# A change to a kernel

A Trainium2 kernel in raw Bass. Each change is traced through the code before it is run; then its result is given, and at the end why.

## The inputs

From the reference program:

~~~python
kernel_name = 'mk_conv_preact_d2_conv_nchw64_c01b0d'
~~~

The reference program's inputs, by name, type and shape:

~~~text
x: float32 [4, 64, 256, 256]
L0_conv_w_hidden: float32 [384, 64]
L0_conv_b_hidden: float32 [384]
L0_conv_w_dw: float32 [384, 3, 3]
L0_conv_b_dw: float32 [384]
L0_conv_w_proj: float32 [64, 128]
L0_conv_b_proj: float32 [64]
L0_conv_ln_w: float32 [128]
L0_conv_ln_b: float32 [128]
L1_conv_w_reduce: float32 [64, 64]
L1_conv_b_reduce: float32 [64]
L1_conv_bn_gamma: float32 [64]
L1_conv_bn_beta: float32 [64]
L1_conv_w_span: float32 [9, 64]
L1_conv_b_span: float32 [9]
L1_conv_w_conv2: float32 [64, 64, 3, 3]
L1_conv_b_conv2: float32 [64]
~~~

## The kernel

This version passes the check below. Parts that the changes do not touch are left out, as marked.

~~~python
from contextlib import ExitStack
import numpy as np
import concourse.bass as bass
from concourse import mybir
ALU = mybir.AluOpType
ACT = mybir.ActivationFunctionType
AX_X = mybir.AxisListType.X
F32 = mybir.dt.float32
F16 = mybir.dt.float16
BF16 = mybir.dt.bfloat16
EXP_AND_LN = 6
RMAX = bass.bass_isa.ReduceOp.max
P = 128
C = 64
W = 256
WP = W + 2
PATCH = 8
R = 8
KQ = 4 * C
KV = KQ + P
# ... lines 21 to 25 left out
GCOL = 64
ORDER = [0, 2, 1, 3]
TAPS = [(dr, dc) for dr in (-1, 0, 1) for dc in (-1, 0, 1)]
def strips_of_layer1(strips):
    return (strips + 1 + 3) // 4 * 4
def build_program(nc, A, NI, S):
    NS = NI * S
    ROWS = NS * R
# ... lines 34 to 42 stand in the diff
        def sb(name, shape, dt=F32):
            return ctx.enter_context(nc.sbuf_tensor(name, shape, dt))
        def sem(name):
            return ctx.enter_context(nc.semaphore(name))
        bank_pair = [ctx.enter_context(nc.psum_tensor(f"banks{i}", [P, 2, 512], F32)) for i in range(4)]
        bank = [bank_pair[i // 2][:, i % 2, :] for i in range(8)]
        gn_scale = sb("gn_scale", [P, 2, NI])
        gn_bias = sb("gn_bias", [P, 2, NI])
        pair_avg = sb("pair_avg", [P, P])
        bn_alpha = sb("bn_alpha", [P, 1])
        bn_shift = sb("bn_shift", [P, 1])
# ... lines 54 to 57 left out
        inv_wscale = sb("inv_wscale", [P, 1])
        dft = sb("dft", [P, P])
        idft = sb("idft", [P, P])
        imag_sign = sb("imag_sign", [P, 2])
        mean_w = sb("mean_w", [P, P])
        ln_wb = sb("ln_wb", [P, 2])
        proj_w = sb("proj_w", [P, C])
# ... lines 65 to 70 stand in the diff
                return ph.enter_context(nc.sbuf_tensor(name, shape, dt))
            wh = tsb("wh", [P, KV])
            w_dw = tsb("w_dw", [P, 9, KV])
            w_all = tsb("w_all", [P, 9, KV])
# ... lines 75 to 83 left out
            step = ph.enter_context(nc.semaphore("weight_step"))
            maxed = ph.enter_context(nc.semaphore("weight_max"))
            zeroed = ph.enter_context(nc.semaphore("zeros_made"))
            stored = ph.enter_context(nc.semaphore("zeros_stored"))
# ... lines 88 to 90 left out
            blk = ph.enter_context(nc.Block())
            loads = [(wh[:, 0:KQ], "wh"), (w_dw[:, :, 0:KQ], "w_dw"), (bh[:, 0:KQ], "b_hidden_rows"),
                     (bdw[:, 0:KQ], "w_dw_rows"), (bd[:, 0:KQ], "b_dw_rows"),
# ... lines 94 to 100 stand in the diff
                    sp.dma_start(v_rows.rearrange("k p -> p k"), A["v_vecs"]).then_inc(turned, 16)
                for dst, name in loads:
                    sp.dma_start(dst, A[name]).then_inc(loaded, 16)
# ... lines 104 to 106 left out
                for part in range(2):
# ... lines 108 to 111 left out
                sp.wait_ge(zeroed, 1)
                sp.dma_start(y1[:, 0:R, :], zrow[:, 0:R, :]).then_inc(stored, 16)
                n = 16
                for r0 in range(R + ROWS, Y1R, 18):
                    k = min(18, Y1R - r0)
                    sp.dma_start(y1[:, r0:r0 + k, :], zrow[:, 0:k, :]).then_inc(stored, 16)
# ... lines 118 to 120 left out
            def _(pool):
                for t in (bh, bdw, bd):
                    last = nc.gpsimd.memset(t[:, KQ:KV], 0.0)
                last.then_inc(v_cleared, 1)
                nc.gpsimd.memset(zrow[:], 0.0).then_inc(zeroed, 1)
# ... lines 126 to 128 left out
            def _(v):
                count = [0]
                def then(ins):
                    count[0] += 1
                    ins.then_inc(step, 1)
                    v.wait_ge(step, count[0])
                v.wait_ge(loaded, 16 * len(loads))
# ... lines 136 to 141 stand in the diff
                then(v.tensor_tensor(btap[:], btap[:], bd[:], ALU.add))
                then(v.scalar_tensor_tensor(w_dw[:], w_all[:], -1.0, w_all[:], ALU.mult, ALU.max))
                then(v.tensor_reduce(wmax[:, 0:1], w_dw[:].rearrange("p t o -> p (t o)"), AX_X, ALU.max))
                then(v.scalar_tensor_tensor(bh[:], btap[:], -1.0, btap[:], ALU.mult, ALU.max))
# ... lines 146 to 165 left out
        def group_norm_params(blk_sems, v, layer, mv, tmp):
            step, asked, answered, count = blk_sems
            def then(ins):
                count[0] += 1
                ins.then_inc(step, 1)
                v.wait_ge(step, count[0])
# ... lines 172 to 189 left out
        with ExitStack() as ph:
            CH = 2 * R
            NC = ROWS // (2 * CH)
            PER = NC // NI
            NST = CH * W // 512
            xc = ph.enter_context(nc.sbuf_tensor("xc", [P, 2, CH * W], F32))
            st = ph.enter_context(nc.sbuf_tensor("st", [P, NC, NST * 6], F32))
            mv = ph.enter_context(nc.sbuf_tensor("mv", [P, NI, 2], F32))
# ... lines 198 to 200 left out
            step = ph.enter_context(nc.semaphore("gn0_step"))
            asked = ph.enter_context(nc.semaphore("gn0_asked"))
            answered = ph.enter_context(nc.semaphore("gn0_answered"))
# ... lines 204 to 250 left out
            def tsb(name, shape, dt=F32):
                return ph.enter_context(nc.sbuf_tensor(name, shape, dt))
            def tsem(name):
                return ph.enter_context(nc.semaphore(name))
# ... lines 255 to 285 left out
            par_ready = tsem("par_ready")
# ... lines 287 to 336 left out
                def store(row, b):
                    for h in range(2):
                        sp.dma_start(y1[:, bass.ds(row, R), 2 * GCOL * h:2 * GCOL * h + 2 * GCOL],
                                     ys[b][C * h:C * h + C]).then_inc(y_stored[b], 16)
# ... lines 341 to 412 left out
                def conv(b, out, tile):
                    n = 0
                    def one(src, dc, w):
                        nonlocal n
                        px = src[:, 16 * tile + dc + 1:16 * tile + dc + 17, :].rearrange("p c r -> p (c r)")
                        r = pe.matmul(out, px, w, start=n == 0, stop=n == 13)
                        n += 1
                        return r
                    for t, (dr, dc) in enumerate(TAPS):
                        one(hi_lo[b][dr + 1], dc, w_hi[:, t, 0:KQ])
                    for j, dc in enumerate((-1, 0, 1)):
                        one(hi_pair[b], dc, w_lo_pair[:, j, 0:KQ])
                    one(hi_side[b], -1, w_lo_one[:, 0, 0:KQ])
                    return one(hi_ind[b], 0, w_lo_one[:, 1, 0:KQ])
# ... lines 427 to 507 left out
                def high_parts(s):
                    act.wait_ge(xn_masked, s + 1)
                    act.copy(hi_all[:, 1:W + 1, :], xn[:]).then_inc(hi_made, 1)
# ... lines 511 to 571 left out
                def params(s, b):
                    if not isinstance(s, int) or s >= 2:
                        v.wait_ge(xn_masked, s - 1)
                    v.tensor_copy(par[b][:], tab0[:, bass.ds(s, 1), :].rearrange("p a k -> p (a k)")).then_inc(par_ready, 1)
# ... lines 576 to 677 left out
        tab1 = sb("tab1", [P, N1 + 2, 10])
        wr = sb("wr", [P, P])
        with ExitStack() as ph:
            def tsb(name, shape, dt=F32):
                return ph.enter_context(nc.sbuf_tensor(name, shape, dt))
            def tsem(name):
                return ph.enter_context(nc.semaphore(name))
# ... lines 685 to 691 left out
            const = tsb("const", [P, NI])
            vecs = tsb("vecs", [P, 3])
            acc = tsb("acc", [P, 8])
            w_loaded = tsem("w_loaded")
# ... lines 696 to 698 left out
            step = tsem("gn1_step")
# ... lines 700 to 728 left out
            def _(pe):
# ... lines 730 to 734 left out
                def products(img, j, b, first):
                    i = img * (NQ // NI) + j
                    pe.wait_ge(y_loaded[b], i * 32 + 32)
                    for h in range(2):
# ... lines 739 to 741 left out
                        last = pe.matmul(bank[bk][:], wrs[:, img, :], yc[b][:, 2 * h:2 * h + 2, :].rearrange("p r w -> p (r w)"),
                                         start=True, stop=True)
                        last.then_inc(r_made, 1)
                for img in range(NI):
# ... lines 746 to 749 left out
                    if NQ // NI > j0:
                        with pe.Fori(j0, NQ // NI) as j:
                            for b in range(4):
                                products(img, j, b, False)
                pe.wait_ge(asked, 3)
                pe.matmul(bank[1][:, 0:2], half_avg[:], acc[:, 0:2], start=True, stop=True).then_inc(answered, 1)
            @blk.vector
            def _(v):
                PERI = 2 * NS // NI
                for i in range(NI):
# ... lines 760 to 767 stand in the diff
                last.then_inc(scaled, 1)
                with v.Fori(0, NQ) as i:
                    for b in range(4):
                        for h in range(2):
                            v.wait_ge(r_made, i * 8 + (2 * b + h + 1))
                            v.bn_stats(rst[:, bass.ds(i * 4 + b, 1), 6 * h:6 * h + 6].rearrange("p a k -> p (a k)"),
                                       bank[2 + 2 * (b % 2) + h][:]).then_inc(r_read, 1)
                v.wait_ge(r_read, 2 * NS)
                for i in range(NI):
                    last = v.bn_aggr(rmv[:, i, :], rst[:, S * i:S * i + S, :].rearrange("p a k -> p (a k)"))
# ... lines 778 to 796 left out
                for kind, src in ((0, gn_scale), (4, gn_bias)):
# ... lines 798 to 804 left out
                    then(v.memset(tab1[C:P, S:NS + 1:S, kind + 2:kind + 3], 0.0))
                    then(v.memset(tab1[0:C, S:NS + 1:S, kind + 3:kind + 4], 0.0))
        with ExitStack() as ph:
            def tsb(name, shape, dt=F32):
                return ph.enter_context(nc.sbuf_tensor(name, shape, dt))
            def tsem(name):
# ... lines 811 to 837 stand in the diff
            zeroed = tsem("zeroed1")
            par_ready = tsem("par1_ready")
            mid_normed = tsem("mid_normed")
            normed = tsem("normed")
# ... lines 842 to 874 stand in the diff
                if NB1 > 1:
                    with eng.Fori(1, NB1) as i:
                        body(i, False)
            @blk.sync
            def _(sp):
                def load_a(r, r1, b):
                    sp.dma_start(xa[b % 2][0:C], y1_by_parity[:, 1, bass.ds(r, 4), :]).then_inc(xa_loaded[b % 2], 16)
                    sp.dma_start(xa[b % 2][C:P], y1_by_parity[:, 0, bass.ds(r1, 4), :]).then_inc(xa_loaded[b % 2], 16)
                def load_b(r, b):
                    sp.dma_start(xb[b][0:C], y1_by_parity[:, 0, bass.ds(r, 5), :]).then_inc(xb_loaded[b], 16)
# ... lines 885 to 916 stand in the diff
            @blk.gpsimd
            def _(pool):
# ... lines 919 to 1149 stand in the diff
    out = {}
    m = np.arange(P)
    row, patch, col = m % 8, m // 64, m // 8 % 8
# ... lines 1153 to 1160 left out
    for f, (pt, u, w, kind) in enumerate(slots):
# ... lines 1162 to 1171 left out
    tab0 = np.ones((P, NS + 2, 6))
# ... lines 1173 to 1179 left out
    tab1 = np.zeros((P, N1 + 2, 10))
# ... lines 1181 to 1192 left out
    for part in range(2):
        for t, (dr, dc) in enumerate(TAPS):
# ... lines 1195 to 1215 left out
    NS, N1 = NI * S, strips_of_layer1(NI * S)
# ... lines 1217 to 1228 left out
    for part in range(2):
# ... lines 1230 to 1239 left out
    span, span_b, sel = np.zeros((P, P), x.dtype), np.zeros((P, 1), x.dtype), np.zeros((P, 9, P), np.float32)
    for part in (0, 64, 96):
# ... lines 1242 to 1250 left out
    for dc in range(3):
# ... lines 1252 to 1261 left out
    A, feeds = {}, {}
    for name, a in arrays.items():
        feeds[f"in_{name}_dram"] = a
        A[name] = nc.dram_tensor(f"in_{name}_dram", a.shape, mybir.dt.from_np(a.dtype), kind="ExternalInput").ap()
# ... lines 1266 to 1270 left out
~~~

## The check

Each version is built for the chip and then run in the instruction-level simulator with its race detector on. The run must end, and the outputs must be finite and agree with the reference within bounds. A version can fail by a data race, a semaphore race, a deadlock, NaN or inf, wrong values, a read of memory that it has not written, or a refusal by the build. The simulator fills memory that was never written with NaN and refuses most reads of bytes that still belong to an earlier tile.

## Change 1, to the kernel above

~~~diff
--- before.py
+++ after.py
@@ -34,9 +34,10 @@
     NG = NS * 4
     NB = NS // 2
     N1 = strips_of_layer1(NS)
-    Y1R = R * (N1 + 1) + 10
+    Y1R = R * (N1 + 2) + 10
     y1 = nc.dram_tensor("y1_scratch", (C, Y1R, W), F32, kind="Internal").ap()
     v_rows = nc.dram_tensor("v_rows_scratch", (11, P), F32, kind="Internal").ap()
+    k_stack = nc.dram_tensor("k_stack_scratch", (4, 32, 3, 256), BF16, kind="Internal").ap()
     y1_by_parity = y1.rearrange("c (r two) w -> c two r w", two=2)
     out_by_parity = A["out"].rearrange("c (r two) w -> c two r w", two=2)
     with ExitStack() as ctx:
@@ -65,6 +66,7 @@
         proj_scale = sb("proj_scale", [P, C])
         proj_shift = sb("proj_shift", [P, C])
         b_proj = sb("b_proj", [P, 1])
+        y_shift = sb("y_shift", [P, 1])
         tab0 = sb("tab0", [P, NS + 2, 6])
         with ExitStack() as ph:
             def tsb(name, shape, dt=F32):
@@ -94,7 +96,7 @@
                      (b_sel[:], "b_sel"), (ln_wb[:], "ln_wb"), (proj_w[:], "w_projT"),
                      (wh[0:C, KQ:KV], "v_hiddenT"), (wh[C:P, KQ:KV], "v_hiddenT"),
                      (dft[:], "dft"), (idft[:], "idft"), (imag_sign[:], "imag_sign"),
-                     (mean_w[:], "mean_w"), (b_proj[:], "b_proj"), (tab0[:], "tab0"), (pair_avg[:], "pair_avg")]
+                     (mean_w[:], "mean_w"), (b_proj[:], "b_proj"), (y_shift[:], "conv_b"), (tab0[:], "tab0"), (pair_avg[:], "pair_avg")]
             @blk.sync
             def _(sp):
                 with nc.allow_non_contiguous_dma(reason="eleven short rows, once"):
@@ -136,6 +138,7 @@
                 v.wait_ge(v_loaded, 16 * 7)
                 then(v.tensor_scalar(proj_scale[:], proj_w[:], ln_wb[:, 0:1], None, ALU.mult))
                 then(v.tensor_scalar(proj_shift[:], proj_w[:], ln_wb[:, 1:2], None, ALU.mult))
+                then(v.tensor_tensor(b_proj[:], b_proj[:], y_shift[:], ALU.add))
                 for t in range(9):
                     then(v.tensor_tensor(w_all[:, t, :], w_dw[:, t, :], wh[:], ALU.mult))
                 then(v.tensor_tensor(btap[:], bh[:], bdw[:], ALU.mult))
@@ -760,8 +763,12 @@
                     last = v.bn_aggr(mv[:, i, :], y_stats[:, PERI * i:PERI * i + PERI, :].rearrange("p a k -> p (a k)"))
                 last.then_inc(step, 1)
                 v.wait_ge(step, 1)
-                count = [1]
+                v.tensor_scalar(mv[:, :, 0], mv[:, :, 0], y_shift[:, 0:1], None, ALU.subtract).then_inc(step, 1)
+                v.wait_ge(step, 2)
+                count = [2]
                 then = group_norm_params((step, asked, answered, count), v, 1, mv, tmp)
+                then(v.tensor_scalar(const[:], gn_scale[:, 1, :], y_shift[:, 0:1], None, ALU.mult))
+                then(v.tensor_tensor(gn_bias[:, 1, :], gn_bias[:, 1, :], const[:], ALU.subtract))
                 v.wait_ge(w_loaded, 64)
                 for i in range(NI):
                     last = v.tensor_scalar(wrs[:, i, :], wr[:], gn_scale[:, 1, i:i + 1], None, ALU.mult)
@@ -811,27 +818,27 @@
                 return ph.enter_context(nc.semaphore(name))
             xa = [tsb(f"xa{b}", [P, 4, W]) for b in range(2)]
             xb = [tsb(f"xb{b}", [P, 5, W]) for b in range(4)]
-            x_mid = [tsb(f"x_mid{b}", [P, 4, WP]) for b in range(2)]
+            x_mid = [tsb(f"x_mid{b}", [P, 4, WP]) for b in range(4)]
             x_up = [tsb(f"x_up{b}", [P, 4, WP]) for b in range(2)]
             x_down = [tsb(f"x_down{b}", [P, 4, WP]) for b in range(2)]
             par = [tsb(f"par1_{b}", [P, 10]) for b in range(4)]
             rn = tsb("rn", [P, 1024])
             prod = [tsb(f"prod{k}", [P, 1024]) for k in range(9)]
-            inv = tsb("inv", [P, 1024])
+            part_sum = tsb("part_sum", [P, 1024])
             ab = tsb("ab", [P, 1024])
             z = [tsb(f"z{b}", [P, 5, WP]) for b in range(2)]
-            pre = tsb("pre", [P, 1024])
-            ab2 = tsb("ab2", [P, 1024])
+            ab2 = [tsb(f"ab2_{b}", [P, 1024]) for b in range(2)]
             res = [tsb(f"res{b}", [P, 1024]) for b in range(2)]
-            kern = tsb("kern", [P, 1024])
-            kern_rest = tsb("kern_rest", [P, 1024])
-            kern_parts = [tsb(f"kern_parts{b}", [P, 1024], BF16) for b in range(2)]
+            k_parts = tsb("k_parts", [P, 3, 256], BF16)
+            k_rest = tsb("k_rest", [P, 256])
+            kern_parts = [tsb(f"kern_parts{b}", [P, 512], BF16) for b in range(4)]
             sel = tsb("sel", [P, 9, P], BF16)
             sel_f = tsb("sel_f", [P, 9, P])
-            span_w = tsb("span_w", [P, P])
+            span_w = tsb("span_w", [P, 32])
             span_b = tsb("span_b", [P, 1])
             conv_w = tsb("conv_w", [P, 6, P])
             conv_b = tsb("conv_b", [P, 1])
+            neg_b = tsb("neg_b", [P, 1])
             w_loaded = tsem("w1_loaded")
             xa_loaded = [tsem(f"xa_loaded{b}") for b in range(2)]
             xb_loaded = [tsem(f"xb_loaded{b}") for b in range(4)]
@@ -842,33 +849,36 @@
             r_done = tsem("r_done")
             rn_ready = tsem("rn_ready")
             kern_made = tsem("kern_made")
-            kern_copied = tsem("kern_copied")
+            high_made = tsem("high_made")
             rest_made = tsem("rest_made")
             second_made = tsem("second_made")
-            parts_ready = tsem("parts_ready")
+            third_made = tsem("third_made")
+            parts_stored = tsem("parts_stored")
+            parts_stacked = tsem("parts_stacked")
             sel_ready = tsem("sel_ready")
             kern_done = tsem("kern_done")
             prod_ready = tsem("prod_ready")
-            half_sum = tsem("half_sum")
             pool_step = tsem("pool_step")
-            sum_step = tsem("sum_step")
+            x_step = tsem("x_step")
             exp_step = tsem("exp_step")
             log_ready = tsem("log_ready")
             z_written = tsem("z_written")
             row_copied = tsem("row_copied")
             z_ready = tsem("z_ready")
             conv_done = [tsem(f"conv_done{h}") for h in range(2)]
-            conv_copied = [tsem(f"conv_copied{h}") for h in range(2)]
             exp2_step = tsem("exp2_step")
             log2_ready = tsem("log2_ready")
-            resid_added = tsem("resid_added")
+            resid_added = [tsem(f"resid_added{h}") for h in range(2)]
             out_ready = tsem("out_ready")
             out_stored = [tsem(f"out_stored{b}") for b in range(2)]
             blk = ph.enter_context(nc.Block())
             b_kern = (bank_pair[0], bank_pair[1])
-            b_r = bank_pair[2]
-            b_c = bank_pair[3]
+            b_x = bank_pair[2]
+            b_c = (bank[6], bank[7])
+            b_r = bank[7]
             flat = lambda t: t[:].rearrange("p a b -> p (a b)")
+            by_half = lambda t: t.rearrange("p (w f) -> p w f", w=2)
+            by_row = lambda t: t.rearrange("p (r w) -> p r w", w=W)
             NB1 = N1 // 4
             def run1(eng, body):
                 body(0, True)
@@ -885,32 +895,59 @@
                     sp.dma_start(xb[b][C:P], y1_by_parity[:, 1, bass.ds(r, 5), :]).then_inc(xb_loaded[b], 16)
                 def store(r, b):
                     for h in range(2):
-                        sp.dma_start(out_by_parity[:, h, bass.ds(r, 4), :],
-                                     res[b % 2][C * h:C * h + C].rearrange("p (r w) -> p r w", w=W)).then_inc(out_stored[b % 2], 16)
+                        sp.dma_start(out_by_parity[:, h, bass.ds(r, 4), :], by_row(res[b][C * h:C * h + C]))\
+                            .then_inc(out_stored[b], 16)
+                def stack_parts(made, read):
+                    sp.wait_ge(third_made, made)
+                    if read is not None:
+                        sp.wait_ge(parts_stacked, read)
+                    sp.dma_start(k_stack.rearrange("q j p f -> (q j) p f"), k_parts[:]).then_inc(parts_stored, 16)
+                def stack_back(stored, b):
+                    sp.wait_ge(parts_stored, stored)
+                    for h in range(2):
+                        for p in range(3):
+                            sp.dma_start(by_half(kern_parts[b][C * h + 18 * p:C * h + 18 * p + 18]),
+                                         k_stack[2 * h:2 * h + 2, 0:18, p, :].rearrange("w j f -> j w f")).then_inc(parts_stacked, 16)
                 def body(i, first):
                     for k in range(4):
-                        to, of, of1 = (i * 16 + n for n in (4 * (k - 2), 4 * (k + 2), 4 * (k + 2) + 1))
-                        strips_normed, strips_out = i * 4 + (k + 1), i * 4 + (k - 1)
+                        to, of, of_a, of_a1 = (i * 16 + n for n in (4 * (k - 3), 4 * (k + 2), 4 * (k + 3), 4 * (k + 3) + 1))
+                        normed_before, made, given = i * 4 + (k + 2), i * 4 + (k + 3), i * 4 + (k - 1)
+                        given_out, stored, read = i * 4 + (k - 2), i * 64 + 16 * (k + 3), i * 384 + 96 * (k + 2)
                         if not first:
-                            to, of, of1 = sp.snap(to), sp.snap(of), sp.snap(of1)
-                            strips_normed, strips_out = sp.snap(strips_normed), sp.snap(strips_out)
-                        if first and k < 2:
-                            sp.wait_ge(normed, strips_normed)
-                        else:
-                            sp.wait_ge(resid_added, strips_out)
-                        load_a(of, of1, (k + 2) % 4)
+                            to, of, of_a, of_a1 = (sp.snap(n) for n in (to, of, of_a, of_a1))
+                            normed_before, made, given = (sp.snap(n) for n in (normed_before, made, given))
+                            given_out, stored, read = sp.snap(given_out), sp.snap(stored), sp.snap(read)
+                        sp.wait_ge(mid_normed, normed_before)
+                        load_a(of_a, of_a1, (k + 1) % 2)
+                        if not (first and k < 3):
+                            sp.wait_ge(out_ready, given_out)
+                            store(to, (k + 1) % 2)
+                        if not (first and k < 2):
+                            sp.wait_ge(resid_added[1], given)
                         load_b(of, (k + 2) % 4)
-                        if not (first and k < 2):
-                            sp.wait_ge(out_ready, strips_out)
-                            store(to, (k - 2) % 4)
-                for dst, name in ((span_w[:], "span_w"), (span_b[:], "span_b"), (sel_f[:], "sel"), (conv_w[:], "conv_w"), (conv_b[:], "conv_b")):
-                    sp.dma_start(dst, A[name]).then_inc(w_loaded, 16)
+                        stack_parts(made, read)
+                        stack_back(stored, (k + 2) % 4)
+                sp.wait_ge(zeroed, 2)
+                for p in range(3):
+                    for h in range(2):
+                        sp.dma_start(sel_f[C * h + 18 * p:C * h + 18 * p + 18], A["sel"][0:18]).then_inc(w_loaded, 16)
+                for dst, name in ((conv_w[:], "conv_w"), (conv_b[:], "conv_b"), (span_w[:], "span_w")):
+                    sp.dma_start(dst, A[name][:, 0:32] if name == "span_w" else A[name]).then_inc(w_loaded, 16)
+                for q in range(4):
+                    sp.dma_start(span_b[32 * q:32 * q + 18], A["span_b"][0:18]).then_inc(w_loaded, 16)
                 for u in range(2):
                     load_a(4 * u, 4 * u + 1, u)
                     load_b(4 * u, u)
+                for u in range(2):
+                    if u == 0:
+                        sp.wait_ge(mid_normed, 1)
+                        load_a(8, 9, 0)
+                    stack_parts(u + 1, 96 * u if u else None)
+                    stack_back(16 * u + 16, u)
                 run1(sp, body)
                 for b in range(2):
-                    sp.wait_ge(out_stored[b], 32 * ((N1 - 2) // 2))
+                    sp.wait_ge(out_stored[b], 32 * ((N1 - 2 - b) // 2))
+                sp.wait_ge(xa_loaded[0], 32 * (N1 // 2 + 2))
                 sp.wait_ge(xa_loaded[1], 32 * (N1 // 2 + 1))
                 sp.wait_ge(xb_loaded[0], 32 * (N1 // 4 + 1))
                 sp.wait_ge(xb_loaded[1], 32 * (N1 // 4 + 1))
@@ -919,231 +956,274 @@
                 for t in x_mid + x_up + x_down + z:
                     last = nc.gpsimd.memset(t[:], 0.0)
                 last.then_inc(zeroed, 1)
-                for t in kern_parts:
+                for t in kern_parts + [sel_f, span_b]:
                     last = nc.gpsimd.memset(t[:], 0.0)
                 last.then_inc(zeroed, 1)
                 def body(i, first):
                     for k in range(4):
-                        for n in range(5):
+                        for n in range(6):
                             pool.wait_ge(prod_ready, i * 36 + (9 * k + n + 2))
+                            if n == 0 and not (first and k == 0):
+                                pool.wait_ge(x_step, i * 8 + 2 * k)
                             if n:
-                                pool.wait_ge(pool_step, i * 16 + (4 * k + n))
-                            ins = nc.gpsimd.tensor_tensor(prod[0][:], prod[0][:], prod[n + 1][:], ALU.add)
-                            ins.then_inc(pool_step if n < 4 else half_sum, 1)
+                                pool.wait_ge(pool_step, i * 24 + (6 * k + n))
+                            nc.gpsimd.tensor_tensor(part_sum[:], prod[0][:] if n == 0 else part_sum[:], prod[n + 1][:], ALU.add)\
+                                .then_inc(pool_step, 1)
                         if not (first and k < 2):
-                            pool.wait_ge(conv_copied[0], i * 4 + (k - 1))
-                            pool.wait_ge(conv_copied[1], i * 4 + (k - 1))
-                            if not (first and k < 4):
-                                pool.wait_ge(out_stored[k % 2], (i * 4 + (k - 2) - k % 2 - 2) * 16 + 32)
-                            nc.gpsimd.tensor_tensor(res[k % 2][:], pre[:], flat(xb[(k - 2) % 4])[:, 0:1024], ALU.add)\
-                                .then_inc(resid_added, 1)
-                            pool.wait_ge(resid_added, i * 4 + (k - 1))
+                            pool.wait_ge(resid_added[0], i * 4 + (k - 1))
+                            pool.wait_ge(resid_added[1], i * 4 + (k - 1))
                             pool.wait_ge(log2_ready, i * 4 + (k - 1))
-                            nc.gpsimd.tensor_tensor(res[k % 2][:], res[k % 2][:], ab2[:], ALU.add).then_inc(out_ready, 1)
+                            nc.gpsimd.tensor_tensor(res[k % 2][:], res[k % 2][:], ab2[k % 2][:], ALU.add).then_inc(out_ready, 1)
                 run1(pool, body)
             @blk.tensor
             def _(pe):
-                def r_product(u, b, h, before):
-                    if h == 0:
-                        pe.wait_ge(mid_normed, u + 1)
-                        if before:
-                            pe.wait_ge(kern_copied, u + 0)
-                    pe.matmul(b_r[:, h, :], wr[:], x_mid[b][:, 2 * h:2 * h + 2, 1:W + 1], start=True, stop=True)\
-                        .then_inc(r_done, 1)
-                def weights(u, h):
-                    if h == 0:
-                        pe.wait_ge(rn_ready, u + 1)
-                    pe.matmul(b_r[:, h, :], span_w[:], rn[:, 512 * h:512 * h + 512], start=True, stop=True)\
-                        .then_inc(kern_made, 1)
-                def conv(k, h, products):
+                def select(n, b, j):
+                    for h in range(2):
+                        px = slice(C * h, C * h + C)
+                        last = pe.matmul(b_kern[j % 2][:, h, :], sel[px, n, :], kern_parts[b][px, :], start=True, stop=True)
+                    last.then_inc(kern_done, 1)
+                def r_product(b, h):
+                    pe.matmul(b_r[:], wr[:], x_mid[b][:, 2 * h:2 * h + 2, 1:W + 1], start=True, stop=True).then_inc(r_done, 1)
+                def weights():
+                    for q in range(4):
+                        last = pe.matmul(b_r[32 * q:32 * q + 32, 0:256], span_w[:], rn[:, 256 * q:256 * q + 256],
+                                         start=True, stop=True)
+                    last.then_inc(kern_made, 1)
+                def conv(b, h, products):
                     for n in products:
                         j, dc = n // 3, n % 3
-                        last = pe.matmul(b_c[:, h, :], conv_w[:, n, :], z[k % 2][:, 2 * h + j:2 * h + j + 2, dc:dc + W],
+                        last = pe.matmul(b_c[h][:], conv_w[:, n, :], z[b][:, 2 * h + j:2 * h + j + 2, dc:dc + W],
                                          start=n == 0, stop=n == 5)
                     if n == 5:
                         last.then_inc(conv_done[h], 1)
                 def body(i, first):
                     for k in range(4):
-                        pe.wait_ge(parts_ready, i * 4 + (k + 1))
-                        for n in range(9):
-                            if not (first and 9 * k + n < 2):
+                        b = k % 2
+                        any_1, any_2 = not (first and k < 1), not (first and k < 2)
+                        if any_2:
+                            conv(b, 1, (2, 3))
+                        for n in range(1, 9):
+                            if not (first and k == 0 and n < 2):
                                 pe.wait_ge(prod_ready, i * 36 + (9 * k + n - 1))
-                            for h in range(2):
-                                last = pe.matmul(b_kern[(9 * k + n) % 2][:, h, :], sel[:, n, :],
-                                                 kern_parts[k % 2][:, 512 * h:512 * h + 512], start=True, stop=True)
-                            last.then_inc(kern_done, 1)
-                            if n < 5 and not (first and k < 2):
-                                conv(k - 2, 1, (n + 1,))
-                            if n in (4, 5):
-                                r_product(i * 4 + (k + 1), (k + 1) % 2, n - 4, True)
-                            if n >= 7:
-                                weights(i * 4 + (k + 1), n - 7)
-                        if not (first and k == 0):
-                            pe.wait_ge(z_ready, i * 4 + k)
-                            if not (first and k == 1):
-                                pe.wait_ge(conv_copied[0], i * 4 + (k - 1))
-                            conv(k - 1, 0, range(6))
-                            if not (first and k == 1):
-                                pe.wait_ge(conv_copied[1], i * 4 + (k - 1))
-                            conv(k - 1, 1, (0,))
-                pe.wait_ge(w_loaded, 80)
+                            select(n, k, 9 * k + n)
+                            if n == 1 and any_2:
+                                conv(b, 1, (4, 5))
+                            if n == 3:
+                                pe.wait_ge(mid_normed, i * 4 + (k + 3))
+                                if any_2:
+                                    pe.wait_ge(resid_added[1], i * 4 + (k - 1))
+                                else:
+                                    pe.wait_ge(rest_made, i * 4 + (k + 2))
+                                r_product((k + 2) % 4, 0)
+                            if n == 4:
+                                pe.wait_ge(rn_ready, i * 8 + (2 * k + 5))
+                                r_product((k + 2) % 4, 1)
+                            if n == 6:
+                                pe.wait_ge(rn_ready, i * 8 + (2 * k + 6))
+                                weights()
+                            if n == 7 and any_1:
+                                pe.wait_ge(z_ready, i * 4 + k)
+                                if any_2:
+                                    pe.wait_ge(resid_added[0], i * 4 + (k - 1))
+                                conv(1 - b, 0, (0, 1, 2))
+                            if n == 8 and any_1:
+                                conv(1 - b, 0, (3, 4, 5))
+                        pe.wait_ge(prod_ready, i * 36 + (9 * k + 8))
+                        pe.wait_ge(parts_stacked, i * 384 + (96 * k + 192))
+                        select(0, (k + 1) % 4, 9 * k + 9)
+                        if any_1:
+                            pe.wait_ge(rest_made, i * 4 + (k + 3))
+                            conv(1 - b, 1, (0, 1))
+                pe.wait_ge(w_loaded, 16 * 13)
                 pe.wait_ge(sel_ready, 1)
-                for h in range(2):
-                    r_product(0, 0, h, False)
-                for h in range(2):
-                    weights(0, h)
+                for u in range(2):
+                    pe.wait_ge(mid_normed, u + 1)
+                    if u:
+                        pe.wait_ge(rest_made, u)
+                    r_product(u, 0)
+                    pe.wait_ge(rn_ready, 2 * u + 1)
+                    r_product(u, 1)
+                    pe.wait_ge(rn_ready, 2 * u + 2)
+                    weights()
+                pe.wait_ge(parts_stacked, 96)
+                select(0, 0, 0)
                 run1(pe, body)
             @blk.scalar
             def _(act):
+                def params(u, b):
+                    act.copy(par[b][:], tab1[:, bass.ds(u, 1), :].rearrange("p a k -> p (a k)")).then_inc(par_ready, 1)
                 def norm(u, b, src, s0, dst, col):
                     p = par[b]
-                    act.activation(dst[b % 2][:, 0:3, 1:W + 1], src[:, s0:s0 + 3, :], ACT.Identity,
+                    act.activation(dst[:, 0:3, 1:W + 1], src[:, s0:s0 + 3, :], ACT.Identity,
                                    bias=p[:, 4:5], scale=p[:, 0:1])
-                    return act.activation(dst[b % 2][:, 3, 1:W + 1], src[:, s0 + 3, :], ACT.Identity,
+                    return act.activation(dst[:, 3, 1:W + 1], src[:, s0 + 3, :], ACT.Identity,
                                           bias=p[:, 4 + col:5 + col], scale=p[:, col:col + 1])
                 def norm_mid(u, b, before):
                     act.wait_ge(xa_loaded[b % 2], (u - b % 2) * 16 + 32)
                     act.wait_ge(par_ready, u + 1)
                     if before:
-                        act.wait_ge(prod_ready, (u - 1) * 9)
-                        act.wait_ge(r_done, (u - 1) * 2)
-                    norm(u, b, xa[b % 2], 0, x_mid, 1).then_inc(mid_normed, 1)
+                        act.wait_ge(prod_ready, (u - 3) * 9)
+                    norm(u, b, xa[b % 2], 0, x_mid[b], 1).then_inc(mid_normed, 1)
                 def norm_up(u, b):
                     act.wait_ge(xb_loaded[b], (u - b) * 8 + 32)
-                    norm(u, b, xb[b], 0, x_up, 2)
+                    if not isinstance(u, int) or u >= 2:
+                        act.wait_ge(prod_ready, (u - 1) * 9)
+                    norm(u, b, xb[b], 0, x_up[b % 2], 2)
                 def norm_down(u, b):
-                    norm(u, b, xb[b], 1, x_down, 3).then_inc(normed, 1)
+                    norm(u, b, xb[b], 1, x_down[b % 2], 3).then_inc(normed, 1)
+                def z_abs(i, k, any_before):
+                    act.wait_ge(x_step, i * 8 + 2 * k)
+                    if any_before:
+                        act.wait_ge(z_written, i * 4 + (k - 1))
+                    act.activation(ab[:], flat(b_x), ACT.Abs).then_inc(exp_step, 1)
+                def z_log(i, k):
+                    act.wait_ge(exp_step, i * 8 + (2 * k - 1))
+                    act.activation(ab[:], ab[:], ACT.Exp, scale=-1.0).then_inc(exp_step, 1)
+                    act.wait_ge(exp_step, i * 8 + 2 * k)
+                    act.activation(ab[:], ab[:], ACT.Ln, bias=1.0).then_inc(log_ready, 1)
                 def edge_rows(i, k):
                     b, masks = (k - 1) % 2, par[(k - 1) % 4][:, 8:10]
                     act.wait_ge(z_written, i * 4 + k)
                     act.activation(z[1 - b][:, 0, 1:W + 1], z[b][:, 4, 1:W + 1], ACT.Copy, scale=masks[:, 0:1]).then_inc(row_copied, 1)
                     act.wait_ge(row_copied, i * 4 + k)
                     act.activation(z[b][:, 4, 1:W + 1], z[b][:, 4, 1:W + 1], ACT.Copy, scale=masks[:, 1:2]).then_inc(z_ready, 1)
-                def second_parts(u, b):
+                def bn_relu(u, h):
+                    act.wait_ge(r_done, u * 2 + (h + 1))
+                    if h == 0 and not (isinstance(u, int) and u == 0):
+                        act.wait_ge(kern_made, u + 0)
+                    act.activation(rn[:, 512 * h:512 * h + 512], b_r[:], ACT.Relu, bias=bn_shift[:, 0:1],
+                                   scale=bn_alpha[:, 0:1]).then_inc(rn_ready, 1)
+                def high_parts(u, before):
+                    act.wait_ge(kern_made, u + 1)
+                    if before:
+                        act.wait_ge(parts_stored, u * 16)
+                    act.activation(k_parts[:, 0, :], b_r[:, 0:256], ACT.Identity, bias=span_b[:, 0:1]).then_inc(high_made, 1)
+                def second_parts(u):
                     act.wait_ge(rest_made, u + 1)
-                    act.copy(kern_parts[b][C:P], kern_rest[C:P]).then_inc(second_made, 1)
-                def bn_relu(u, before):
-                    act.wait_ge(r_done, u * 2 + 2)
-                    if before:
-                        act.wait_ge(kern_made, u * 2)
-                    act.activation(rn[:], flat(b_r), ACT.Relu, bias=bn_shift[:, 0:1],
-                                   scale=bn_alpha[:, 0:1]).then_inc(rn_ready, 1)
-                def weights_copy(u, b, before):
-                    act.wait_ge(kern_made, u * 2 + 2)
-                    if before:
-                        act.wait_ge(rest_made, u + 0)
-                    if not isinstance(u, int) or u >= 2:
-                        act.wait_ge(kern_done, (u - 1) * 9)
-                    act.activation(kern[:], flat(b_r), ACT.Identity, bias=span_b[:, 0:1])
-                    act.activation(kern_parts[b][:], flat(b_r), ACT.Identity, bias=span_b[:, 0:1]).then_inc(kern_copied, 1)
-                def conv_copy(i, k, h):
-                    act.wait_ge(conv_done[h], i * 4 + (k - 1))
-                    part = slice(512 * h, 512 * h + 512)
-                    act.activation(ab2[:, part], b_c[:, h, :], ACT.Abs, bias=conv_b[:, 0:1]).then_inc(exp2_step, 1)
-                    act.activation(pre[:, part], b_c[:, h, :], ACT.Relu, bias=conv_b[:, 0:1]).then_inc(conv_copied[h], 1)
+                    act.copy(k_parts[:, 1, :], k_rest[:]).then_inc(second_made, 1)
+                def conv_abs(v, b, h, ring_used):
+                    act.wait_ge(conv_done[h], v + 1)
+                    if ring_used:
+                        act.wait_ge(out_ready, v - 1)
+                    act.activation(ab2[b][:, 512 * h:512 * h + 512], b_c[h][:], ACT.Abs, bias=conv_b[:, 0:1]).then_inc(exp2_step, 1)
+                def conv_log(i, k):
+                    act.wait_ge(exp2_step, i * 12 + (3 * (k - 2) + 2))
+                    act.activation(ab2[k % 2][:], ab2[k % 2][:], ACT.Exp, scale=-1.0).then_inc(exp2_step, 1)
+                    act.wait_ge(exp2_step, i * 12 + (3 * (k - 2) + 3))
+                    act.activation(ab2[k % 2][:], ab2[k % 2][:], ACT.Ln, bias=1.0).then_inc(log2_ready, 1)
                 def body(i, first):
                     for k in range(4):
-                        if not (first and k == 0):
-                            act.wait_ge(sum_step, i * 12 + 3 * k)
-                            if not (first and k == 1):
-                                act.wait_ge(z_written, i * 4 + (k - 1))
-                            act.activation(ab[:], inv[:], ACT.Abs).then_inc(exp_step, 1)
-                            act.wait_ge(exp_step, i * 8 + (2 * k - 1))
-                            act.activation(ab[:], ab[:], ACT.Exp, scale=-1.0).then_inc(exp_step, 1)
-                            act.wait_ge(exp_step, i * 8 + 2 * k)
-                            act.activation(ab[:], ab[:], ACT.Ln, bias=1.0).then_inc(log_ready, 1)
+                        any_1, any_2 = not (first and k < 1), not (first and k < 2)
                         u1, b1 = i * 4 + (k + 1), (k + 1) % 4
-                        norm_mid(u1, b1, not (first and k == 0))
+                        u2, b2 = i * 4 + (k + 2), (k + 2) % 4
+                        params(u2, b2)
+                        norm_mid(u2, b2, not (first and k < 2))
+                        if any_1:
+                            z_abs(i, k, any_2)
+                        if any_2:
+                            conv_abs(i * 4 + (k - 2), k % 2, 1, False)
+                        if any_1:
+                            z_log(i, k)
+                        bn_relu(u2, 0)
                         norm_up(u1, b1)
-                        if not (first and k == 0):
+                        bn_relu(u2, 1)
+                        if any_1:
                             edge_rows(i, k)
-                        bn_relu(u1, True)
                         norm_down(u1, b1)
-                        if not (first and k < 2):
-                            if not (first and k == 2):
-                                act.wait_ge(out_ready, i * 4 + (k - 2))
-                            conv_copy(i, k, 0)
-                        weights_copy(u1, (k + 1) % 2, True)
-                        if not (first and k < 2):
-                            conv_copy(i, k, 1)
-                        second_parts(u1, (k + 1) % 2)
-                        if not (first and k < 2):
-                            act.wait_ge(exp2_step, i * 12 + (3 * (k - 1) - 1))
-                            act.activation(ab2[:], ab2[:], ACT.Exp, scale=-1.0).then_inc(exp2_step, 1)
-                            act.wait_ge(exp2_step, i * 12 + 3 * (k - 1))
-                            act.activation(ab2[:], ab2[:], ACT.Ln, bias=1.0).then_inc(log2_ready, 1)
+                        high_parts(u2, True)
+                        second_parts(u2)
+                        if any_2:
+                            conv_log(i, k)
+                        if any_1:
+                            conv_abs(i * 4 + (k - 1), (k + 1) % 2, 0, not (first and k < 3))
                 act.add_instruction(mybir.InstLoadActFuncSet(name=nc.get_next_instruction_name(),
                                                              act_func_set_id=EXP_AND_LN, engine=mybir.EngineType.Activation, ins=[], outs=[]))
                 act.wait_ge(zeroed, 2)
-                act.wait_ge(w_loaded, 80)
+                act.wait_ge(w_loaded, 16 * 13)
+                params(0, 0)
+                params(1, 1)
                 norm_mid(0, 0, False)
+                norm_mid(1, 1, False)
                 norm_up(0, 0)
                 norm_down(0, 0)
-                bn_relu(0, False)
-                weights_copy(0, 0, False)
-                second_parts(0, 0)
+                for u in range(2):
+                    bn_relu(u, 0)
+                    bn_relu(u, 1)
+                    high_parts(u, u > 0)
+                    second_parts(u)
                 run1(act, body)
             @blk.vector
             def _(v):
-                def params(u, b):
-                    if not isinstance(u, int) or u >= 4:
-                        v.wait_ge(normed, u - 3)
-                        v.wait_ge(z_ready, u - 3)
-                    v.tensor_copy(par[b][:], tab1[:, bass.ds(u, 1), :].rearrange("p a k -> p (a k)")).then_inc(par_ready, 1)
-                def z_finish(i, k, third):
+                def add_to_x(of):
+                    v.tensor_tensor(flat(b_x), flat(b_x), of[:], ALU.add).then_inc(x_step, 1)
+                def z_finish(i, k, any_before):
                     b = (k - 1) % 2
                     v.wait_ge(log_ready, i * 4 + k)
-                    if third:
+                    if any_before:
+                        v.wait_ge(conv_done[0], i * 4 + (k - 1))
+                    if not (isinstance(i, int) and k < 3):
                         v.wait_ge(conv_done[1], i * 4 + (k - 2))
-                    if not (isinstance(i, int) and k == 1):
-                        v.wait_ge(conv_done[0], i * 4 + (k - 1))
-                    v.scalar_tensor_tensor(z[b][:, 1:5, 1:W + 1], inv[:].rearrange("p (r w) -> p r w", w=W), 0.0,
-                                           ab[:].rearrange("p (r w) -> p r w", w=W), ALU.max, ALU.add).then_inc(z_written, 1)
-                def rest(u, b):
-                    v.wait_ge(kern_copied, u + 1)
-                    v.tensor_tensor(kern_rest[C:P], kern[C:P], kern_parts[b][C:P], ALU.subtract).then_inc(rest_made, 1)
-                def third_parts(u, b):
+                    v.scalar_tensor_tensor(z[b][:, 1:5, 1:W + 1], by_row(flat(b_x)), 0.0, by_row(ab[:]),
+                                           ALU.max, ALU.add).then_inc(z_written, 1)
+                def rest(u):
+                    v.wait_ge(high_made, u + 1)
+                    if not (isinstance(u, int) and u == 0):
+                        v.wait_ge(third_made, u + 0)
+                    v.scalar_tensor_tensor(k_rest[:], b_r[:, 0:256], span_b[:, 0:1], k_parts[:, 0, :], ALU.add, ALU.subtract)\
+                        .then_inc(rest_made, 1)
+                def third_parts(u):
                     v.wait_ge(second_made, u + 1)
-                    v.tensor_tensor(kern_parts[b][96:P], kern_rest[96:P], kern_parts[b][96:P], ALU.subtract).then_inc(parts_ready, 1)
+                    v.tensor_tensor(k_parts[:, 2, :], k_rest[:], k_parts[:, 1, :], ALU.subtract).then_inc(third_made, 1)
+                def residual(i, k, age, h):
+                    b, rb = (k - age) % 2, (k - age) % 4
+                    strip = i * 4 + (k - age)
+                    part = slice(512 * h, 512 * h + 512)
+                    if h:
+                        v.wait_ge(exp2_step, i * 12 + (3 * (k - age) + 2))
+                    else:
+                        v.wait_ge(exp2_step, i * 12 + (3 * (k - age) + 1))
+                        if not (isinstance(i, int) and k - age < 2):
+                            v.wait_ge(out_stored[b], (strip - 2 - b) * 16 + 32)
+                    v.wait_ge(xb_loaded[rb], (strip - rb) * 8 + 32)
+                    v.scalar_tensor_tensor(res[b][:, part], b_c[h][:], neg_b[:, 0:1], flat(xb[rb])[:, part],
+                                           ALU.max, ALU.add).then_inc(resid_added[h], 1)
                 def body(i, first):
                     for k in range(4):
                         b = k % 2
+                        any_1, any_2 = not (first and k < 1), not (first and k < 2)
                         for n, (dr, dc) in enumerate(TAPS):
-                            src = {-1: x_up, 0: x_mid, 1: x_down}[dr][b]
+                            src = {-1: x_up[b], 0: x_mid[k], 1: x_down[b]}[dr]
                             v.wait_ge(kern_done, i * 36 + (9 * k + n + 1))
                             if n == 0:
                                 v.wait_ge(normed, i * 4 + (k + 1))
-                            if n == 0 and not (first and k == 0):
-                                v.wait_ge(sum_step, i * 12 + 3 * k)
-                            if n < 6 and not (first and k == 0):
-                                v.wait_ge(half_sum, i * 4 + k)
-                            v.tensor_tensor(prod[n][:].rearrange("p (r w) -> p r w", w=W),
-                                            flat(b_kern[(9 * k + n) % 2]).rearrange("p (r w) -> p r w", w=W),
-                                            src[:, :, 1 + dc:1 + dc + W], ALU.mult).then_inc(prod_ready, 1)
-                            if n == 2 and not (first and k == 0):
-                                z_finish(i, k, not (first and k < 3))
-                            if n == 3:
-                                params(i * 4 + (k + 2), (k + 2) % 4)
-                        for n, (a, c) in enumerate(((prod[6], prod[7]), (inv, prod[8]), (inv, prod[0]))):
-                            if n == 0:
-                                v.wait_ge(prod_ready, i * 36 + (9 * k + 9))
-                                if not (first and k == 0):
-                                    v.wait_ge(z_written, i * 4 + k)
-                            else:
-                                v.wait_ge(sum_step, i * 12 + (3 * k + n))
-                            if n == 1:
-                                rest(i * 4 + (k + 1), (k + 1) % 2)
-                            if n == 2:
-                                third_parts(i * 4 + (k + 1), (k + 1) % 2)
-                                v.wait_ge(half_sum, i * 4 + (k + 1))
-                            v.tensor_tensor(inv[:], a[:], c[:], ALU.add).then_inc(sum_step, 1)
-                v.wait_ge(zeroed, 1)
-                v.wait_ge(w_loaded, 80)
+                            if n < 7 and any_1:
+                                v.wait_ge(pool_step, i * 24 + (6 * (k - 1) + max(n, 1)))
+                            to = flat(b_x) if n == 7 else prod[n][:]
+                            v.tensor_tensor(by_row(to), by_row(flat(b_kern[(9 * k + n) % 2])), src[:, :, 1 + dc:1 + dc + W],
+                                            ALU.mult).then_inc(prod_ready, 1)
+                            if n == 0 and any_1:
+                                v.wait_ge(x_step, i * 8 + (2 * k - 1))
+                                v.wait_ge(pool_step, i * 24 + 6 * k)
+                                add_to_x(part_sum)
+                            if n == 2 and any_2:
+                                residual(i, k, 2, 1)
+                            if n == 4 and any_1:
+                                z_finish(i, k, any_2)
+                            if n == 6:
+                                rest(i * 4 + (k + 2))
+                        v.wait_ge(prod_ready, i * 36 + (9 * k + 9))
+                        add_to_x(prod[8])
+                        third_parts(i * 4 + (k + 2))
+                        if any_1:
+                            residual(i, k, 1, 0)
+                v.wait_ge(zeroed, 2)
+                v.wait_ge(w_loaded, 16 * 13)
                 nc.vector.tensor_copy(sel[:], sel_f[:]).then_inc(sel_ready, 1)
-                params(0, 0)
-                params(1, 1)
-                rest(0, 0)
-                third_parts(0, 0)
+                v.tensor_scalar(neg_b[:], conv_b[:], -1.0, None, ALU.mult).then_inc(sel_ready, 1)
+                v.wait_ge(sel_ready, 2)
+                for u in range(2):
+                    rest(u)
+                    third_parts(u)
                 run1(v, body)
 def shape_constants(NI, S):
     NS, N1 = NI * S, strips_of_layer1(NI * S)
~~~

### Trace

1. Hunks in order.
 - Y1R grows by R; new DRAM `k_stack` (4,32,3,256) bf16.
 - `y_shift` [P,1], loaded from `conv_b`, is added to `b_proj`.
 - Layer 1: the mean loses `y_shift`, and `gn_bias` loses scale times shift through `const`.
 - Buffers: four `x_mid`, two `ab2`, `part_sum`, `k_parts`, `k_rest`, four `kern_parts` of 512, narrow `span_w`, `neg_b`.
 - Semaphores: `high_made`, `third_made`, `parts_stored`, `parts_stacked`, `x_step`, `resid_added[2]`.
 - Banks: `b_x` = 4,5; `b_c` = 6,7; `b_r` = 7, shared with `b_c[1]`.
 - Sync, Pool, PE, ACT and DVE bodies are rewritten.

2. Does the shift cancel? y1 becomes y+c. `max(conv, neg_b) + xb` gives relu(conv+c)-c+y+c, which is the wanted residual. The group mean is corrected before `group_norm_params`, with `count = [2]` matching two increments. The new bias b-s*c applied to y+c gives s*y+b. `const` is written under `then` and read after its wait. `b_proj` is changed after all loads. The lines turning `gn_bias` into `const` and `tab1` later are left out, but they follow this correction.

3. Bounds. The last body has k index N1-1 and loads strip N1+2: `r1` = 4(N1+2)+1, end 4N1+13 in a parity, so 8N1+26 rows, exactly Y1R. `load_b` ends at 8N1+18. The zero fill runs to Y1R. Table rows reach N1+1 of N1+2. Stores cover strips 0..N1-4. NS is a multiple of 4 by the layer-0 chunks, so N1 = NS+4 and NS+1 strips are stored. The final waits are 32(N1-2)/2 for b=0 and 32(N1-4)/2 for b=1, matching. `xa_loaded[0]` counts N1/2+2 strips and buffer 1 N1/2+1, both right.

4. Kernel parts layout. `weights` writes four 32-partition quadrants from `span_w` [P,32], so all 128 partitions of `b_r[:, 0:256]` are written. The store puts (q j) p f; the return takes quarters 2h, 2h+1 and 18 rows into partitions 64h+18p, ending at 54 of 64. `sel_f` is loaded at the same rows; the remainder is memset, and Sync waits `zeroed` 2 first. Loads number 6+3+4 = 13, matching `16 * 13`. The columns of `sel` and `span` are filled on left-out lines; `for part in (0, 64, 96)` shows part 0 as one copy.

5. Do the handoffs of parts hold? A stack-back adds 96. Body k waits `read` = 96(k+2), all earlier strips, then stores strip k+2. PE waits 96k+192 before `select(0, ...)` of strip k+1. `high_parts(u)` waits `parts_stored` 16u, so `k_parts` is free. `kern_parts[(k+2)%4]` held strip k-2; `third_made` k+3 comes after DVE used all its selections. Only one strip's return DMAs are in flight at a time, so no partial count can pass a wait.

6. Can two engines meet in bank 7? In body k: conv h=1 finishes after n=1; ACT reads it under `conv_done[1]`; DVE reads after `exp2_step` 3(k-2)+2; `r_product` waits `resid_added[1]` k-1. Its h=1 waits `rn_ready` 2k+5, `weights` 2k+6. ACT reads on `kern_made` k+3, DVE `rest` on `high_made`, and `conv(..., 1, (0, 1))` waits `rest_made` k+3. For k=0,1 there is no convolution there, and `rest_made` k+2 guards. The open group (0,1), then (2,3), (4,5) has only selections in banks 0-3 between its pieces, so no start clears its bits.

7. Bank 6: conv h=0 of strip k-1 waits `resid_added[0]` k-1, strip k-2. ACT reads next, then DVE on `exp2_step` 3(k-1)+1. Closed. The selections use row groups 0 and 64 but write different banks; the Trainium skill's PSUM page forbids different row tiles in one bank, and here they never share one.

8. `b_x`: product n=7 writes; `prod_ready` 9k+9 precedes the add of `prod[8]` (`x_step` 2k+1); the next body waits 2k-1 and `pool_step` 6k, then adds `part_sum`. ACT waits 2k. Does product n=7 overwrite before `z_finish`, issued after n=4, has read? Its `kern_done` needs select 7, which waited `prod_ready` 9k+6, the product n=5 issued after `z_finish` on the strict-FIFO engine. Closed, although the old `z_written` wait is gone. Every DVE operation here has at most one PSUM tensor input, the limit the skill's PSUM page gives.

9. Pool chain: steps 1..6 read `prod[1]`..`prod[6]`; DVE rewrites `prod[n]` after 6(k-1)+max(n,1). Pool rewrites `part_sum` after `x_step` 2k. At i=1, k=0 the values are 18+max(n,1) and 8, consistent. `prod[8]` was read under the waited `x_step`.

10. z: `z_finish` for strip k-1 waits strip k-3 on both conv halves and strip k-2 on h=0. Row 0 of the other buffer is read only by h=0 of strip k-2. `edge_rows` then follows `z_written`. No early overwrite.

11. Inputs. `xa` strip k+3 replaces strip k+1 after `mid_normed` k+2. `xb` strip k+2 replaces k-2 after `resid_added[1]` k-1. `x_mid` waits 9(u-3), four buffers; `x_up` 9(u-1), two. `par[(k+2)%4]` is rewritten after the edge rows of strip k-2 in the body before, on the same ACT queue, and ACT waits for `conv_done[0]`, which followed `z_ready`. `res` waits 16(s-b): strip 2 waits 32, right. `ab2` waits `out_ready` v-1.

12. Deadlock by hand. Prologue: mid 0, `r_product`, `bn_relu` twice, `weights`, high, rest, second, third, store, return; then strip 1 likewise, with `rest_made` 1 and `parts_stored` 16 reachable. Body k: ACT's conv_abs h=1 needs PE n=1; DVE n=2 residual needs that; PE n=3 needs the residual; `bn_relu(u2, 0)` needs PE n=3; PE n=4 needs it; `z_finish` needs `log_ready` and convolutions of PE's earlier bodies; `edge_rows` then high parts let DVE pass n=6. PE n=7 needs `z_ready`, already possible. The end residual needs conv_abs h=0, which needs PE n=8 and `out_ready` k-2 from Pool's previous body. Sync's store of strip k-3 comes before the waits on this body's end. No cycle. The last trip uses the same counts.

13. Space: the strip buffers gain 8256+1536+1024 bytes and lose 8192+384, about 2.2 KiB on roughly 150 KiB for this phase, well below 208 KiB. Sync now snaps ten values per strip; the register bound is not given in the Trainium skill.

14. Weighing: the riskiest new access is bank 7 shared by weights and conv h=1, closed by `pe.wait_ge(rest_made, i * 4 + (k + 3))` and the `resid_added[1]` wait. No fault was met; what remains is left-out host layout and register count. The forecast is a pass.

Verdict before the run: it passes the check (chance of passing: 81 in 100).

### Result

The version failed with a semaphore race.

~~~text
SemaphoreRace: The program ends on core 0 but no engine of the core is ordered after these semaphore increments. Wait for each on core 0 before the program ends (a plain Pool drain also waits for Pool's own DMAs):
  semaphore $184 parts_stacked: SP (I-4161) (incremented it to 12784), SP (I-4162) (incremented it to 12800), SP (I-4163) (incremented it to 12816), 2 more, and last SP (I-4166) (incremented it to 12864)
~~~

## Trying a fix

The message names six SP increments of `parts_stacked`, 12784 to 12864, with no engine ordered after them at the end. Each `stack_back` adds 96. The prologue returns strips 0 and 1, and body k returns strip k+2, so N1+2 strips are returned: 12864 = 96 * 134, hence N1 = 132. The last PE wait, `i * 384 + (96 * k + 192)` at i = 32, k = 3, asks for 12768 = 96 * 133. Sync's last `read` is lower, 12672. The final strip's six DMAs are therefore never waited for; the change introduced them and changed the closing waits only for `out_stored` and `xa_loaded`. A repair can wait for the full count, 96 * (N1 + 2). Sync issued these DMAs and already closes its other loads there. The closing counts of `parts_stored`, `xa_loaded`, `xb_loaded` and `out_stored` are complete.

~~~diff
--- before.py
+++ after.py
@@ -948,4 +948,5 @@
                 for b in range(2):
                     sp.wait_ge(out_stored[b], 32 * ((N1 - 2 - b) // 2))
+                sp.wait_ge(parts_stacked, 96 * (N1 + 2))
                 sp.wait_ge(xa_loaded[0], 32 * (N1 // 2 + 2))
                 sp.wait_ge(xa_loaded[1], 32 * (N1 // 2 + 1))
~~~

The added wait asks for 12864 at N1 = 132, exactly the last value in the message, so Sync is ordered after all six increments. It cannot deadlock: every return DMA has been issued by Sync before it, and none waits on a later instruction. It takes no space and no register in a loop. The remaining risk is a wrong value on left-out host lines that the end-of-program error hid. Chance of passing: 91 in 100.

The patched version passed the check.

The run confirms that one closing wait cures the fault, though the version was not run on a chip. It stands after the loop and holds only Sync's end. Sync's last `read` is not "lower, 12672": `i * 384 + 96 * (k + 2)` gives 12768, the same as PE's last wait. Leaving out both the store and the return of strip N1+1 would be another place to mend, but it was not run; leaving out the return alone, with its wait for `parts_stored`, would leave that store's increment unwaited.

## Why change 1 failed

The rule comes from the message: some engine must be ordered after every DMA's increment before the program ends. Before the change the kernel parts were made by compute engines inside SBUF, with no DMA to close. The late copies fill `kern_parts` for strip N1+1, which PE never selects, so no output depends on them. Whether a chip suffers from DMAs still in flight at the end is not settled here.

The trace in hindsight. Step 5 went wrong by what it left out. It quotes "PE waits 96k+192 before `select(0, ...)` of strip k+1", then closes the semaphore on buffer reuse and on partial counts, and never compares the last increment with the last wait. Return copies run one strip ahead of their consumer, so the final strip has none.

Step 3 did this very check for `out_stored` and `xa_loaded`, yet did not ask which of Sync's DMA semaphores had no closing line. The change's own `sp.wait_ge(xa_loaded[0], 32 * (N1 // 2 + 2))` showed that prefetches past the last strip need such a wait. Step 12's "The last trip uses the same counts" passed over the same gap.

Step 14's "No fault was met" therefore falls. The patched version needed only the missing wait, and the waits that steps 6, 7 and 8 rest on were left as they are.

To carry over. When a change adds a DMA semaphore, above all in a loop that prefetches ahead of its consumer, compute the last value posted and the highest value awaited anywhere; under this checker some engine of the core must be ordered after each increment before the program ends.
